# A change to a kernel

A Trainium2 kernel in Tile for eight cores. Each change is traced through the code before it is run; then its result is given, and at the end why.

## The inputs

From the reference program:

~~~python
kernel_name = 'mk_flamingo_gated_d1_seqx_r8_b3f39c'
~~~

The reference program's inputs, by name, type and shape, before any split over the cores:

~~~text
x: bfloat16 [16, 128, 256]
ctx_2048: bfloat16 [16, 128, 256]
g_xattn: bfloat16 [1]
g_ffn: bfloat16 [1]
L0_xattn_ssm_kernel: bfloat16 [16, 256]
L0_xattn_D: bfloat16 [16]
L0_ffn_w_router: bfloat16 [256, 32]
L0_ffn_corr_bias: bfloat16 [32]
L0_ffn_gate_w: bfloat16 [32, 256, 176]
L0_ffn_up_w: bfloat16 [32, 256, 176]
L0_ffn_down_w: bfloat16 [32, 176, 256]
L0_ffn_sh_gate_w: bfloat16 [256, 352]
L0_ffn_sh_up_w: bfloat16 [256, 352]
L0_ffn_sh_down_w: bfloat16 [352, 256]
~~~

## The kernel

This version passes the check below. Lines that stand in the diff are not repeated here, as marked.

~~~python
import numpy as np
import concourse.bass as bass
from concourse import mybir
from concourse.kernels.custom_comms.operand import get_peer_info
from concourse.libnrt import PhysicalAddress, logical_to_physical_core_id
dt = mybir.dt
ALU = mybir.AluOpType
ACT = mybir.ActivationFunctionType
AX = mybir.AxisListType
ET = mybir.EngineType
F32, F32R, BF16, F16, I32 = dt.float32, dt.float32r, dt.bfloat16, dt.float16, dt.int32
E, M, H = 32, 176, 256
EPS = 1e-5
SKIP = 64
ALLC = ("core_a", "core_b", "hbm")
def input_shard_spec():
    return {
        "x": (None, ALLC, None),
        "ctx_2048": (None, ALLC, None),
        "L0_xattn_ssm_kernel": (ALLC, None),
        "L0_xattn_D": (ALLC,),
    }
# ... lines 23 to 46 stand in the diff
    ):
        kpad = cp.tile([2, 384], BF16, name="kpad")
# ... lines 49 to 79 stand in the diff
        nc.sync.dma_start(out=shg[:], in_=ins["L0_ffn_sh_gate_w"].rearrange("(p k) m -> p k m", k=2))
# ... lines 81 to 215 stand in the diff
        pr = sp.tile([128, 16, 6], F32, name="pr")
        nc.vector.tensor_tensor(pr[:, :, 0:3], s4[:, :, 0:3], s4[:, :, 1:4], ALU.add)
        nc.vector.tensor_tensor(pr[:, :, 3:5], s4[:, :, 0:2], s4[:, :, 2:4], ALU.add)
        nc.vector.tensor_tensor(pr[:, :, 5:6], s4[:, :, 0:1], s4[:, :, 3:4], ALU.add)
        gs = sp.tile([128, 16], F32, name="gs")
        nc.vector.tensor_reduce(gs[:], pr[:], AX.X, ALU.max)
        m8 = sp.tile([128, 2, 8], F32, name="m8")
        for h in range(2):
            nc.vector.max(m8[:, h], gs[:, 8 * h:8 * h + 8])
        low = sp.tile([128, 16], F32, name="low")
        nc.vector.tensor_tensor(low[:].rearrange("p (h g) -> p h g", h=2), gs[:].rearrange("p (h g) -> p h g", h=2), m8[:, :, 3:4].broadcast_to([128, 2, 8]), ALU.is_lt)
        mk = sp.tile([128, 2, E], F32, name="mk")
        nc.vector.scalar_tensor_tensor(mk[:].rearrange("p h (g f) -> p (h g) f", f=4), low[:].unsqueeze(2).broadcast_to([128, 16, 4]), -1e30, s4, ALU.mult, ALU.add)
        m6 = sp.tile([128, 2, 8], F32, name="m6")
        for h in range(2):
# ... lines 231 to 257 stand in the diff
            g_ = wp.tile([128, 2, 2, M], BF16, name=f"gw{c}")
            u_ = wp.tile([128, 2, 2, M], BF16, name=f"uw{c}")
            d_ = wp.tile([128, 3, H], BF16, name=f"dw{c}")
            gw.append(g_); uw.append(u_); dw.append(d_)
            for s in range(2):
                slot = offs[0:1, 2 * c + s:2 * c + s + 1]
                o = nc.values_load(slot, engines=(ET.SP,), skip_runtime_bounds_check_because=why)
                op = nc.values_load(slot, engines=(ET.Pool,), skip_runtime_bounds_check_because=why)
                def ld(eng, dst, src):
                    eng.dma_start(out=dst, in_=src, bounds_check="skip_entire_dma")
                for t_, nm_ in ((g_, "L0_ffn_gate_w"), (u_, "L0_ffn_up_w")):
# ... lines 269 to 345 stand in the diff
                def mask(r):
                    return get_peer_info(peer(r), peer(0)).peer_dma_mask
                r = arm.logical % 8
# ... lines 349 to 359 stand in the diff
~~~

## The check

Each version is built for the chip and then run in the instruction-level simulator with its race detector on. The run must end, and the outputs must be finite and agree with the reference within bounds. A version can fail by a data race, a semaphore race, a deadlock, NaN or inf, wrong values, a read of memory that it has not written, or a refusal by the build. The simulator fills memory that was never written with NaN and refuses most reads of bytes that still belong to an earlier tile. Tile gives a tile its slot at its first write; tiles of one tag take their slots in the order in which the code first writes them, while other ready work may be reordered; a deadlock over slots is found when the kernel is built. The race detector takes semaphore waits and drains, with what follows from them, as order. Queue order serves between TensorE's matmuls and transposes, except in the row-tile case below; on another engine it does not order a compute instruction's write after an earlier compute instruction's read, whatever the distance. It also counts as data races, when nothing orders them, two engines on one PSUM bank and 32-partition quadrant, reads included; two matmuls from different row tiles of one tiling mode into one bank and quadrant; and two Pool instructions in which different Q7 cores both read or both write the same 16 partitions, the cores being counted from each operand's start partition. A wait on an engine's compute instruction covers its earlier compute instructions. Most reads of SBUF or PSUM bytes last written under another tensor's name are refused, padding included.

## Change 1, to the kernel above

~~~diff
--- before.py
+++ after.py
@@ -23,24 +23,29 @@
 def sub(ap, offset, dims):
     return bass.AP(ap.tensor, ap.offset + offset, [list(ap.ap[0])] + [list(d) for d in dims])
 def constants():
+    import ml_dtypes
     eye = np.eye(128, dtype=np.float32)
-    tri = np.triu(np.ones((128, 128), np.float32), 1)
-    iota = np.broadcast_to(np.arange(32, dtype=np.float32), (128, 32))
-    ev = np.broadcast_to(np.arange(128, dtype=np.float32)[:, None], (128, 2))
-    import ml_dtypes
-    return np.concatenate([eye, eye[:, ::-1], tri, iota, ev], axis=1).astype(ml_dtypes.bfloat16)
+    desc = np.broadcast_to(SKIP - np.arange(E, dtype=np.float32), (128, E))
+    col = (SKIP - np.arange(128, dtype=np.float32))[:, None]
+    first = np.concatenate([eye, eye[:, ::-1]], axis=1)
+    second = np.concatenate([desc, np.concatenate([col, col], axis=1)], axis=1)
+    return first.astype(ml_dtypes.bfloat16), second.astype(ml_dtypes.bfloat16)
 def kernel(tc, ins, outs):
+    with tc.manual_schedule():
+        emit(tc, ins, outs)
+def emit(tc, ins, outs):
     nc = tc.nc
     x, ctx = ins["x"], ins["ctx_2048"]
     out = outs[0]
-    cst_np = constants()
-    cst_d = nc.inline_tensor(cst_np, name="consts")
-    gat = nc.dram_tensor("gathered", [16, 128, 256], BF16)
+    c1_np, c2_np = constants()
+    c1_d = nc.inline_tensor(c1_np, name="consts1")
+    c2_d = nc.inline_tensor(c2_np, name="consts2")
+    gats = [nc.dram_tensor(f"gathered{r}", [16, 16, 256], BF16) for r in range(1, 8)]
     with (
         tc.sbuf_pool(name="const", bufs=1) as cp,
         tc.sbuf_pool(name="wts", bufs=1) as wp,
         tc.sbuf_pool(name="work", bufs=1) as sp,
-        tc.sbuf_pool(name="ring", bufs=3) as rp,
+        tc.sbuf_pool(name="ring", bufs=4) as rp,
         tc.psum_pool(name="big", bufs=4) as pg,
         tc.psum_pool(name="small", bufs=2) as pt,
         tc.psum_pool(name="accs", bufs=1) as pa,
@@ -49,31 +54,31 @@
         nc.vector.memset(kpad[:], 0.0)
         warm = cp.tile([128, 512], BF16, name="warm")
         nc.vector.memset(warm[:], 0.0)
+        epsc = cp.tile([128, 1], F32, name="epsc")
+        nc.vector.memset(epsc[:], EPS)
+        c1 = cp.tile([128, 256], BF16, name="c1")
+        c2 = cp.tile([128, E + 2], BF16, name="c2")
         xs = sp.tile([128, 2, 256], BF16, name="xs")
+        xr = sp.tile([128, 2, 256], BF16, name="xr")
         cs = sp.tile([128, 2, 256], BF16, name="cs")
-        cst = cp.tile([128, cst_np.shape[1]], BF16, name="cst")
-        nc.sync.dma_start(out=cs[:, 0], in_=ctx[:, 0:8, :])
-        nc.scalar.dma_start(out=cst[:], in_=cst_d[:, :])
+        nc.scalar.dma_start(out=c1[:], in_=c1_d[:, :])
+        nc.sync.dma_start(out=cs[:], in_=ctx.rearrange("b (g r) l -> (b g) r l", r=2))
         nc.sync.dma_start(out=kpad[:, 127:383], in_=ins["L0_xattn_ssm_kernel"][:, :])
-        nc.scalar.dma_start(out=xs[:, 0], in_=x[:, 0:8, :])
-        nc.sync.dma_start(out=cs[:, 1], in_=ctx[:, 8:16, :])
-        nc.scalar.dma_start(out=xs[:, 1], in_=x[:, 8:16, :])
+        nc.sync.dma_start(out=xs[:], in_=x.rearrange("b (g r) l -> (b g) r l", r=2))
         dsk = cp.tile([128, 2], BF16, name="dsk")
         nc.gpsimd.dma_start(out=dsk[:], in_=ins["L0_xattn_D"][:].partition_broadcast(128))
         gx = cp.tile([128, 2], BF16, name="gx")
         nc.gpsimd.dma_start(out=gx[:, 0:1], in_=ins["g_xattn"][:].partition_broadcast(128))
         nc.gpsimd.dma_start(out=gx[:, 1:2], in_=ins["g_ffn"][:].partition_broadcast(128))
-        bias = cp.tile([128, E], BF16, name="bias")
-        nc.gpsimd.dma_start(out=bias[:], in_=ins["L0_ffn_corr_bias"][:].partition_broadcast(128))
-        wr = cp.tile([128, 2, E], BF16, name="wr")
-        nc.gpsimd.dma_start(out=wr[:], in_=ins["L0_ffn_w_router"].rearrange("(p k) e -> p k e", k=2))
-        idb, flip, tri = cst[:, 0:128], cst[:, 128:256], cst[:, 256:384]
-        iota, ev = cst[:, 384:416], cst[:, 416:417]
+        idb, flip = c1[:, 0:128], c1[:, 128:256]
+        desc, col = c2[:, 0:E], c2[:, E:E + 1]
         hank = cp.tile([128, 2, 256], BF16, name="hank")
         toep = cp.tile([128, 2, 256], F32R, name="toep")
         for h in range(2):
             src = kpad[h:h + 1, :]
             nc.sync.dma_start(out=hank[:, h], in_=bass.AP(src.tensor, src.offset, [list(src.ap[0]), [1, 128], [1, 256]]))
+        for h in range(2):
+            nc.sync.dma_start(out=xr[:, h], in_=x[:, 8 * h:8 * h + 8, :])
         shg = wp.tile([128, 2, 352], BF16, name="shg")
         shu = wp.tile([128, 2, 352], BF16, name="shu")
         shd = wp.tile([128, 3, H], BF16, name="shd")
@@ -81,135 +86,198 @@
         nc.sync.dma_start(out=shu[:], in_=ins["L0_ffn_sh_up_w"].rearrange("(p k) m -> p k m", k=2))
         for b, (o, w) in enumerate(((0, 112), (112, 128), (240, 112))):
             nc.sync.dma_start(out=shd[0:w, b], in_=ins["L0_ffn_sh_down_w"][o:o + w])
-        epsc = cp.tile([128, 1], F32, name="epsc")
-        nc.vector.memset(epsc[:], EPS)
+        def warmup(n):
+            for _ in range(n):
+                w_ = pg.tile([128, 512], F32, name="gu")
+                nc.tensor.matmul(w_[:], warm[:, 0:128], warm[:], start=True, stop=True)
         dum = cp.tile([128, 1], F32, name="dum")
-        nc.scalar.activation(dum[:], epsc[:], ACT.Silu)
+        nc.scalar.activation(dum[:], epsc[:], ACT.Sqrt)
+        warmup(7)
+        kt = sp.tile([128, 2, 256], BF16, name="kt")
+        qt = sp.tile([128, 2, 256], F32, name="qt")
+        def transposed(dst, src, dtype, ident):
+            tp = pt.tile([128, 2, 2, 128], dtype, name="tp")
+            for c in range(2):
+                for r in range(2):
+                    nc.tensor.transpose(tp[:, c, r], src[:, r, 128 * c:128 * c + 128], ident)
+            for c in range(2):
+                nc.scalar.copy(dst[:, c].rearrange("s (p r) -> s r p", r=2), tp[:, c])
+        transposed(kt, cs, BF16, idb)
+        warmup(3)
+        mv = sp.tile([128, 2, 2], F32, name="mv")
+        for r in range(2):
+            st = sp.tile([128, 6], F32, name=f"st{r}")
+            nc.vector.bn_stats(st[:], xs[:, r])
+            nc.vector.bn_aggr(mv[:, r], st[:])
+        sd = sp.tile([128, 2], F32, name="sd")
+        nc.scalar.activation(sd[:].unsqueeze(2), mv[:, :, 1:2], ACT.Sqrt, bias=epsc[:])
+        rs = sp.tile([128, 2], F32, name="rs")
+        nc.vector.reciprocal(rs[:], sd[:])
+        nm = sp.tile([128, 2], F32, name="nm")
+        nc.vector.scalar_tensor_tensor(nm[:].unsqueeze(2), mv[:, :, 0:1], -1.0, rs[:].unsqueeze(2), ALU.mult, ALU.mult)
         idf = cp.tile([128, 128], F32, name="idf")
         nc.gpsimd.tensor_copy(idf[:], idb)
+        kvs = [[sp.tile([128, 1024], F32R, name=f"kv{h}{c}") for c in range(2)] for h in range(2)]
+        def head_cols(t, c, h):
+            return t[:, c].rearrange("s (b h i) -> s b h i", h=2, i=8)[:, :, h]
+        def make_kv(eng, h, c):
+            k3 = head_cols(kt, c, h)
+            eng.tensor_tensor(
+                kvs[h][c][:].rearrange("p (i b j) -> p i b j", i=8, j=8),
+                k3.rearrange("p b i -> p i b").unsqueeze(3).broadcast_to([128, 8, 16, 8]),
+                k3.unsqueeze(1).broadcast_to([128, 8, 16, 8]),
+                ALU.mult,
+            )
+        make_kv(nc.vector, 0, 0)
+        make_kv(nc.gpsimd, 0, 1)
+        q = sp.tile([128, 2, 256], F32, name="q")
+        for r in range(2):
+            nc.scalar.activation(q[:, r], xs[:, r], ACT.Identity, bias=nm[:, r:r + 1], scale=rs[:, r:r + 1])
+        def make_toep(h):
+            tt = pt.tile([128, 256], F32, name="tp")
+            nc.tensor.matmul(tt[:], flip, hank[:, h], start=True, stop=True)
+            nc.vector.scalar_tensor_tensor(toep[:, h, 0:128], idb, dsk[:, h:h + 1], tt[:, 0:128], ALU.mult, ALU.add)
+            nc.scalar.copy(toep[:, h, 128:256], tt[:, 128:256])
+        make_toep(0)
+        warmup(2)
+        transposed(qt, q, F32, idf[:])
+        ys, ps = {}, {}
+        def conv(h, t):
+            for n in range(2):
+                sl = slice(512 * n, 512 * n + 512)
+                y = pg.tile([128, 512], F32, name="gu")
+                for s in range(t + 1):
+                    o = 128 * (t - s)
+                    nc.tensor.matmul(y[:], toep[:, h, o:o + 128], kvs[h][s][:, sl], start=(s == 0), stop=(s == t))
+                ys[h, t, n] = y
+        def times_q(h, t, n, via_pool=False):
+            if (h, t) not in ps:
+                ps[h, t] = sp.tile([128, 1024], F32R, name=f"p{h}{t}")
+            y, p = ys[h, t, n], ps[h, t]
+            q3 = head_cols(qt, t, h).rearrange("p b i -> p i b")[:, 4 * n:4 * n + 4]
+            eng = nc.vector
+            if via_pool:
+                yc = sp.tile([128, 512], F32, name=f"yc{h}{t}{n}")
+                nc.scalar.copy(yc[:], y[:])
+                y, eng = yc, nc.gpsimd
+            eng.tensor_tensor(
+                p[:, 512 * n:512 * n + 512].rearrange("p (i b j) -> p i b j", i=4, j=8),
+                y[:].rearrange("p (i b j) -> p i b j", i=4, j=8),
+                q3.unsqueeze(3).broadcast_to([128, 4, 16, 8]),
+                ALU.mult,
+            )
+        x1p = [pa.tile([128, 256], F32, name=f"x1p{h}") for h in range(2)]
+        def sum_heads(h, t, n):
+            for i in range(4 * n, 4 * n + 4):
+                nc.tensor.matmul(x1p[h][:, 128 * t:128 * t + 128], ps[h, t][:, 128 * i:128 * i + 128], idr[:], start=False, stop=(i == 7 and t == 1))
+        def residual(h):
+            nc.tensor.matmul(x1p[h][:], idb, xr[:, h], start=True, stop=False)
+        conv(0, 0)
+        times_q(0, 0, 0)
+        times_q(0, 0, 1)
+        make_toep(1)
+        make_kv(nc.vector, 1, 0)
+        conv(0, 1)
+        tg = cp.tile([128, 2], F32, name="tg")
+        nc.scalar.activation(tg[:], gx[:], ACT.Tanh)
         idr = cp.tile([128, 128], F32R, name="idr")
-        nc.gpsimd.tensor_copy(idr[:], idb)
+        nc.gpsimd.tensor_scalar(idr[:], idb, tg[:, 0:1], None, ALU.mult)
+        nc.scalar.activation(dum[:], epsc[:], ACT.Sqrt)
+        make_kv(nc.gpsimd, 1, 1)
+        times_q(0, 1, 0)
+        times_q(0, 1, 1)
+        residual(0)
+        sum_heads(0, 0, 0)
+        sum_heads(0, 0, 1)
+        conv(1, 0)
+        sum_heads(0, 1, 0)
+        sum_heads(0, 1, 1)
+        bias = cp.tile([128, E], BF16, name="bias")
+        wr = cp.tile([128, 2, E], BF16, name="wr")
+        nc.gpsimd.dma_start(out=wr[:], in_=ins["L0_ffn_w_router"].rearrange("(p k) e -> p k e", k=2))
+        nc.gpsimd.dma_start(out=bias[:], in_=ins["L0_ffn_corr_bias"][:].partition_broadcast(128))
+        nc.gpsimd.dma_start(out=c2[:], in_=c2_d[:, :])
+        times_q(1, 0, 0)
+        times_q(1, 0, 1, via_pool=True)
         idh = cp.tile([128, 128], F16, name="idh")
         nc.gpsimd.tensor_copy(idh[:], idb)
-        neg = cp.tile([128, 1], BF16, name="neg")
-        nc.gpsimd.memset(neg[:], -float(SKIP))
-        one = cp.tile([128, 1], BF16, name="one")
-        nc.gpsimd.memset(one[:], 1.0)
+        onem = cp.tile([128, 128], BF16, name="onem")
+        nc.gpsimd.memset(onem[:], 1.0)
         comb = sp.tile([128, 2, 128], BF16, name="comb")
         nc.gpsimd.memset(comb[:], 0.0)
         bias2 = cp.tile([128, E], F32, name="bias2")
         nc.gpsimd.tensor_scalar(bias2[:], bias[:], 2.0, None, ALU.mult)
-        tg = cp.tile([128, 2], F32, name="tg")
+        colf = cp.tile([128, 1], F32, name="colf")
+        nc.gpsimd.tensor_copy(colf[:], col)
+        conv(1, 1)
         x1s = sp.tile([128, 2, 256], F32, name="x1s")
         xn = sp.tile([128, 2, 256], F16, name="xn")
-        kts, qts = [], []
-        for h in range(2):
-            kt = sp.tile([128, 2, 128], BF16, name=f"kt{h}")
-            tp = pt.tile([128, 256], BF16, name="tp")
-            for c in range(2):
-                nc.tensor.transpose(tp[:, 128 * c:128 * c + 128], cs[:, h, 128 * c:128 * c + 128], idb)
-            nc.scalar.copy(kt[:].rearrange("p c f -> p (c f)"), tp[:])
-            kts.append(kt)
-        mv = sp.tile([128, 2, 2], F32, name="mv")
-        for h in range(2):
-            st = sp.tile([128, 6], F32, name=f"st{h}")
-            nc.vector.bn_stats(st[:], xs[:, h])
-            nc.vector.bn_aggr(mv[:, h], st[:])
-        ve = sp.tile([128, 2], F32, name="ve")
-        nc.vector.tensor_scalar(ve[:].unsqueeze(2), mv[:, :, 1:2], EPS, None, ALU.add)
-        gi = sp.tile([128, 2], I32, name="gi")
-        nc.vector.tensor_scalar(gi[:], ve[:].bitcast(I32), 1, None, ALU.logical_shift_right)
-        rs = sp.tile([128, 2], F32, name="rs")
-        nc.vector.tensor_scalar(rs[:].bitcast(I32), gi[:], -1, 0x5F3759DF, ALU.mult, ALU.add)
-        nt = sp.tile([128, 2], F32, name="nt")
-        for _ in range(3):
-            nc.gpsimd.tensor_tensor(nt[:], rs[:], rs[:], ALU.mult)
-            nc.gpsimd.tensor_tensor(nt[:], nt[:], ve[:], ALU.mult)
-            nc.gpsimd.tensor_scalar(nt[:], nt[:], -0.5, 1.5, ALU.mult, ALU.add)
-            nc.gpsimd.tensor_tensor(rs[:], rs[:], nt[:], ALU.mult)
-        nm = sp.tile([128, 2], F32, name="nm")
-        nc.gpsimd.tensor_tensor(nm[:].unsqueeze(2), mv[:, :, 0:1], rs[:].unsqueeze(2), ALU.mult)
-        nc.gpsimd.tensor_scalar(nm[:], nm[:], -1.0, None, ALU.mult)
-        kvs = []
-        for h in range(2):
-            kv = []
-            for c in range(2):
-                v = sp.tile([128, 1024], F32R, name=f"kv{h}{c}")
-                k3 = kts[h][:, c].rearrange("p (b i) -> p b i", i=8)
-                (nc.gpsimd if (h, c) == (1, 1) else nc.vector).tensor_tensor(
-                    v[:].rearrange("p (i b j) -> p i b j", i=8, j=8),
-                    k3.rearrange("p b i -> p i b").unsqueeze(3).broadcast_to([128, 8, 16, 8]),
-                    k3.unsqueeze(1).broadcast_to([128, 8, 16, 8]),
-                    ALU.mult,
-                )
-                kv.append(v)
-            kvs.append(kv)
-        for h in range(2):
-            tt = pt.tile([128, 256], F32, name="tp")
-            nc.tensor.matmul(tt[:], flip, hank[:, h], start=True, stop=True)
-            nc.vector.scalar_tensor_tensor(toep[:, h, 0:128], idb, dsk[:, h:h + 1], tt[:, 0:128], ALU.mult, ALU.add)
-            nc.scalar.copy(toep[:, h, 128:256], tt[:, 128:256])
-        for h in range(2):
-            q = sp.tile([128, 256], F32, name=f"q{h}")
-            nc.scalar.activation(q[:], xs[:, h], ACT.Identity, bias=nm[:, h:h + 1], scale=rs[:, h:h + 1])
-            qt = sp.tile([128, 2, 128], F32, name=f"qt{h}")
-            tp = pt.tile([128, 256], F32, name="tp")
-            for c in range(2):
-                nc.tensor.transpose(tp[:, 128 * c:128 * c + 128], q[:, 128 * c:128 * c + 128], idf[:])
-            nc.scalar.copy(qt[:].rearrange("p c f -> p (c f)"), tp[:])
-            qts.append(qt)
-        nc.scalar.activation(tg[:], gx[:], ACT.Tanh)
-        nc.scalar.activation(dum[:], tg[:, 0:1], ACT.Square)
-        nc.scalar.activation(dum[:], dum[:], ACT.Sqrt)
+        xnt = sp.tile([128, 2, 256], F16, name="xnt")
         sd2 = sp.tile([128, 2], F32, name="sd2")
         rs2 = sp.tile([128, 2], F32, name="rs2")
-        for h in range(2):
-            kv = kvs[h]
-            x1p = pa.tile([128, 256], F32, name=f"x1p{h}")
-            for t in range(2):
-                p = rp.tile([128, 1024], F32R, name="p")
-                for n in range(2):
-                    sl = slice(512 * n, 512 * n + 512)
-                    y = pg.tile([128, 512], F32, name="gu")
-                    for s in range(t + 1):
-                        o = 128 * (t - s)
-                        nc.tensor.matmul(y[:], toep[:, h, o:o + 128], kv[s][:, sl], start=(s == 0), stop=(s == t))
-                    q3 = qts[h][:, t].rearrange("p (b i) -> p i b", i=8)[:, 4 * n:4 * n + 4]
-                    nc.vector.tensor_tensor(
-                        p[:, sl].rearrange("p (i b j) -> p i b j", i=4, j=8),
-                        y[:].rearrange("p (i b j) -> p i b j", i=4, j=8),
-                        q3.unsqueeze(3).broadcast_to([128, 4, 16, 8]),
-                        ALU.mult,
-                    )
-                for i in range(8):
-                    lhs = p[:, 128 * i:128 * i + 128]
-                    nc.tensor.matmul(x1p[:, 128 * t:128 * t + 128], lhs, idr[:], start=(i == 0), stop=(i == 7))
-            nc.vector.scalar_tensor_tensor(x1s[:, h], x1p[:], tg[:, 0:1], xs[:, h], ALU.mult, ALU.add)
+        mv2 = [sp.tile([128, 2], F32, name=f"mv2{h}") for h in range(2)]
+        def norm_stats(h):
             st = sp.tile([128, 6], F32, name=f"st2{h}")
-            nc.vector.bn_stats(st[:], x1s[:, h])
-            mv2 = sp.tile([128, 2], F32, name=f"mv2{h}")
-            nc.vector.bn_aggr(mv2[:], st[:])
-            nc.scalar.activation(sd2[:, h:h + 1], mv2[:, 1:2], ACT.Sqrt, bias=epsc[:])
+            nc.vector.bn_stats(st[:], x1p[h][:])
+            nc.vector.bn_aggr(mv2[h][:], st[:])
+            nc.scalar.activation(sd2[:, h:h + 1], mv2[h][:, 1:2], ACT.Sqrt, bias=epsc[:])
+        def norm_apply(h):
             nc.vector.reciprocal(rs2[:, h:h + 1], sd2[:, h:h + 1])
-            nc.vector.tensor_scalar(xn[:, h], x1s[:, h], mv2[:, 0:1], rs2[:, h:h + 1], ALU.subtract, ALU.mult)
-        nc.scalar.activation(dum[:], sd2[:, 1:2], ACT.Silu)
-        xnt = sp.tile([128, 2, 256], F16, name="xnt")
-        combT = sp.tile([128, 256], BF16, name="combT")
-        sel = sp.tile([128, 32], BF16, name="sel")
-        offs = sp.tile([1, 33], I32, name="offs")
-        for h in range(2):
+            nc.vector.tensor_scalar(xn[:, h], x1p[h][:], mv2[h][:, 0:1], rs2[:, h:h + 1], ALU.subtract, ALU.mult)
+        def norm_transpose(h):
             tp = pt.tile([128, 2, 128], F16, name="tp")
             for k in range(2):
                 nc.tensor.transpose(tp[:, k], sub(xn[:], h * 256 + k, [[2, 128]]), idh[:])
-            (nc.scalar.copy if h == 0 else nc.vector.tensor_copy)(xnt[:, :, 128 * h:128 * h + 128], tp[:])
+            return tp
         lg = pt.tile([128, 2, E], F32, name="tp")
-        for h in range(2):
+        def logits(h):
             for k in range(2):
                 nc.tensor.matmul(lg[:, h], xnt[:, k, 128 * h:128 * h + 128], wr[:, k], start=(k == 0), stop=(k == 1))
+        times_q(1, 1, 0)
+        norm_stats(0)
+        times_q(1, 1, 1)
+        residual(1)
+        sum_heads(1, 0, 0)
+        sum_heads(1, 1, 0)
+        sum_heads(1, 0, 1)
+        norm_apply(0)
+        sum_heads(1, 1, 1)
+        tp0 = norm_transpose(0)
+        nc.scalar.copy(xnt[:, :, 0:128], tp0[:])
+        logits(0)
+        norm_stats(1)
+        nc.scalar.activation(dum[:], sd2[:, 1:2], ACT.Silu)
+        norm_apply(1)
+        tp1 = norm_transpose(1)
+        nc.vector.tensor_copy(xnt[:, :, 128:256], tp1[:])
+        logits(1)
         th = sp.tile([128, 2, E], F32, name="th")
         nc.scalar.activation(th[:], lg[:], ACT.Tanh, scale=0.5)
         sc = sp.tile([128, 2, E], F32, name="sc")
         nc.gpsimd.tensor_scalar(sc[:], th[:], 0.5, 0.5, ALU.mult, ALU.add)
+        for h in range(2):
+            nc.scalar.copy(x1s[:, h], x1p[h][:])
+        acc = [pa.tile([128, 256], F32, name=f"x1p{h}") for h in range(2)]
+        def gate_up(w, lhs):
+            gu = pg.tile([128, 512], F32, name="gu")
+            for f, g in ((0, 0), (256, 1)):
+                for k in range(2):
+                    nc.tensor.matmul(gu[0:w, f:f + 256], lhs(g, k), xnt[:, k], start=(k == 0), stop=(k == 1))
+            sil = rp.tile([128, 256], BF16, name="sil")
+            nc.scalar.activation(sil[0:w], gu[0:w, 0:256], ACT.Silu)
+            return gu, sil
+        def down_mm(a, w, rows, first, last):
+            for h in range(2):
+                nc.tensor.matmul(acc[h][:], a[0:w, 128 * h:128 * h + 128], rows, start=first, stop=last)
+        pending = []
+        for b, (o, w) in enumerate(((0, 112), (112, 128), (240, 112))):
+            gu, sil = gate_up(w, lambda g, k: (shg, shu)[g][:, k, o:o + w])
+            up = rp.tile([128, 256], BF16, name="up")
+            nc.scalar.copy(up[0:w], gu[0:w, 256:512])
+            a = sp.tile([128, 256], BF16, name=f"sha{b}")
+            nc.gpsimd.tensor_tensor(a[0:w], up[0:w], sil[0:w], ALU.mult)
+            pending.append((a, w, shd[0:w, b]))
+        closing = pending.pop()
         sfc = sp.tile([128, 2, E], F32, name="sfc")
         nc.vector.tensor_tensor(sfc[:], th[:], bias2[:].unsqueeze(1).broadcast_to([128, 2, E]), ALU.add)
         s4 = sfc[:].rearrange("p h (g f) -> p (h g) f", f=4)
@@ -231,27 +299,41 @@
             nc.vector.max(m6[:, h], mk[:, h])
         for h in range(2):
             nc.vector.scalar_tensor_tensor(comb[:, h, 0:E], mk[:, h], m6[:, h, 5:6], sc[:, h], ALU.is_ge, ALU.mult)
-        oc = pt.tile([128, 40], F32, name="tp")
-        for h in range(2):
-            nc.tensor.matmul(oc[:, 0:1], comb[:, h], one[:], start=(h == 0), stop=(h == 1))
-        act = sp.tile([128, 1], BF16, name="act")
-        nc.vector.tensor_scalar(act[:], oc[:, 0:1], 0.0, None, ALU.is_gt)
-        actf = sp.tile([128, 1], F32, name="actf")
-        nc.vector.tensor_scalar(actf[:], oc[:, 0:1], 0.0, None, ALU.is_gt)
-        ps = pt.tile([128, 1], F32, name="tp")
-        nc.tensor.matmul(ps[:], tri, act[:], start=True, stop=True)
-        pos = sp.tile([128, 1], F32, name="pos")
-        nc.vector.tensor_copy(pos[:], ps[:])
-        nc.vector.tensor_scalar(sel[:], iota, pos[:], actf[:], ALU.is_equal, ALU.mult)
-        ob = pt.tile([128, 40], F32, name="tp")
-        nc.tensor.matmul(ob[:, 0:32], ev.broadcast_to([128, 128]), sel[:], start=True, stop=False)
-        nc.tensor.matmul(ob[:, 0:32], neg[:].broadcast_to([128, 128]), sub(sel[:], 0, [[2, 16], [0, 2]]), start=False, stop=True)
-        nc.tensor.matmul(ob[:, 32:33], one[:].broadcast_to([128, 128]), act[:], start=True, stop=True)
-        nc.vector.tensor_scalar(offs[:], ob[0:1, 0:33], float(SKIP), None, ALU.add)
-        tp = pt.tile([128, 2, 128], BF16, name="tp")
-        for h in range(2):
-            nc.tensor.transpose(tp[:, h], comb[:, h], idb)
-        nc.scalar.copy(combT[:].rearrange("p (h t) -> p h t", h=2), tp[:])
+        oc = pt.tile([128, E], F32, name="tp")
+        for h in range(2):
+            nc.tensor.matmul(oc[:], onem[:], comb[:, h, 0:E], start=(h == 0), stop=(h == 1))
+        combT = sp.tile([128, 256], BF16, name="combT")
+        tpc = pt.tile([128, 2, 128], BF16, name="tp")
+        for h in range(2):
+            nc.tensor.transpose(tpc[:, h], comb[:, h], idb)
+        nc.scalar.copy(combT[:].rearrange("p (h t) -> p h t", h=2), tpc[:])
+        key = sp.tile([128, 4, E], F32, name="key")
+        val = sp.tile([128, E], F32, name="val")
+        sel = sp.tile([128, E], BF16, name="sel")
+        offs = sp.tile([1, E], I32, name="offs")
+        fill = sp.tile([1, E], F32, name="fill")
+        cnt = sp.tile([1, E], F32, name="cnt")
+        num = sp.tile([1, 1], F32, name="num")
+        numi = sp.tile([1, 1], I32, name="numi")
+        nc.vector.scalar_tensor_tensor(key[:, 0], oc[:], 0.0, desc, ALU.is_gt, ALU.mult)
+        for r in range(4):
+            sl = slice(8 * r, 8 * r + 8)
+            v = val[:, sl]
+            nc.vector.max(v, key[:, r])
+            v2 = val[0:1, sl].rearrange("p (c s) -> p s c", s=2)
+            f2 = fill[:, sl].rearrange("p (c s) -> p s c", s=2)
+            o2 = offs[:, sl].rearrange("p (c s) -> p s c", s=2)
+            nc.vector.tensor_scalar(o2[:, 0], v2[:, 0], -1.0, float(SKIP), ALU.mult, ALU.add)
+            nc.vector.scalar_tensor_tensor(f2[:, 1], v2[:, 1], 0.0, v2[:, 0], ALU.is_equal, ALU.mult)
+            nc.vector.tensor_tensor(f2[:, 0], f2[:, 1], v2[:, 1], ALU.add)
+            nc.vector.tensor_scalar(o2[:, 1], f2[:, 0], -1.0, float(SKIP), ALU.mult, ALU.add)
+            nc.vector.tensor_scalar(sel[:, sl], v, colf[:], None, ALU.is_equal)
+            if r == 0:
+                nc.vector.tensor_scalar(cnt[:], key[0:1, 0], 0.0, None, ALU.is_gt)
+                nc.vector.tensor_reduce(num[:], cnt[:], AX.X, ALU.add)
+                nc.vector.tensor_copy(numi[:], num[:])
+            if r < 3:
+                nc.vector.match_replace(key[:, r + 1], v, key[:, r], 0.0)
         why = "slots past the last used pair hold an index out of bounds on purpose: their load is skipped"
         gw, uw, dw = [], [], []
         for c in range(16):
@@ -269,77 +351,76 @@
                     ld(nc.sync, t_[:, s].rearrange("p k m -> p (k m)"), ins[nm_][bass.ds(o, 1)].rearrange("e (p k) m -> (e p) (k m)", k=2))
                 rows = lambda v: ins["L0_ffn_down_w"][bass.ds(v, 1)].rearrange("e m h -> (e m) h")
                 if s == 0:
-                    ld(nc.sync, d_[0:112, 0], rows(o)[0:112])
+                    if c % 2:
+                        ld(nc.sync, d_[0:112, 0], rows(o)[0:112])
+                    else:
+                        ld(nc.gpsimd, d_[0:112, 0], rows(op)[0:112])
                     ld(nc.gpsimd, d_[0:64, 1], rows(op)[112:176])
                 else:
                     ld(nc.gpsimd, d_[64:128, 1], rows(op)[0:64])
                     ld(nc.gpsimd, d_[0:112, 2], rows(op)[64:176])
-        nexp = nc.values_load(offs[0:1, 32:33], engines=(ET.PE, ET.Activation, ET.DVE), min_val=SKIP, max_val=SKIP + E)
-        acc = [pa.tile([128, 256], F32, name=f"x1p{h}") for h in range(2)]
-        def block(w, lhs, mults):
-            gu = pg.tile([128, 512], F32, name="gu")
-            for f, g in ((0, 0), (256, 1)):
-                for k in range(2):
-                    nc.tensor.matmul(gu[0:w, f:f + 256], lhs(g, k), xnt[:, k], start=(k == 0), stop=(k == 1))
-            sil = rp.tile([128, 256], BF16, name="sil")
-            nc.scalar.activation(sil[0:w], gu[0:w, 0:256], ACT.Silu)
-            a = rp.tile([128, 256], BF16, name="a")
-            nc.vector.tensor_tensor(a[0:w], gu[0:w, 256:512], sil[0:w], ALU.mult)
-            if mults:
-                a2 = rp.tile([128, 256], BF16, name="a2")
-                for lo, hi, m in mults:
-                    nc.vector.tensor_tensor(a2[lo:hi], a[lo:hi], m[lo:hi], ALU.mult)
-                a = a2
-            return a
-        def down_mm(a, w, rows, first, last):
-            for h in range(2):
-                nc.tensor.matmul(acc[h][:], a[0:w, 128 * h:128 * h + 128], rows, start=first, stop=last)
-        def routed(c):
-            gm = rp.tile([128, 2, 2, 64], BF16, name="gm")
-            um = rp.tile([128, 2, 2, 64], BF16, name="um")
-            for dst, src in ((gm, gw[c]), (um, uw[c])):
-                nc.scalar.copy(dst[:], sub(src[:], 112, [[176, 2], [240, 2], [1, 64]]))
+        def combine_rows(c):
             cbp = pt.tile([128, 2, 256], F32, name="tp")
-            cbs = rp.tile([128, 2, 256], BF16, name="cbs")
             for s in range(2):
                 g = 2 * c + s
                 nc.tensor.matmul(cbp[:, s], sel[:, g:g + 1].broadcast_to([128, 128]), combT[:], start=True, stop=True)
+            cbs = rp.tile([128, 2, 256], BF16, name="cbs")
             nc.scalar.copy(cbs[:], cbp[:])
-            raw, mid = (gw[c], uw[c]), (gm, um)
+            return cbs
+        started = [False]
+        def flush(queue, keep):
+            while len(queue) > keep:
+                a, w, rows = queue.pop(0)
+                down_mm(a, w, rows, not started[0], False)
+                started[0] = True
+        def routed(c, queue, cbs, more):
+            raw = (gw[c], uw[c])
+            mid = [rp.tile([128, 2, 2, 64], BF16, name=f"mid{g}") for g in range(2)]
+            nxt = None
             for b, (w, lhs, mults) in enumerate((
-                (112, lambda g, k: raw[g][:, 0, k, 0:112], ((0, 112, cbs[:, 0]),)),
-                (112, lambda g, k: raw[g][:, 1, k, 64:176], ((0, 112, cbs[:, 1]),)),
-                (128, lambda g, k: mid[g][:, k].rearrange("p s m -> p (s m)"), ((0, 64, cbs[:, 0]), (64, 128, cbs[:, 1]))),
+                (112, lambda g, k: raw[g][:, 0, k, 0:112], ((0, 112, 0),)),
+                (112, lambda g, k: raw[g][:, 1, k, 64:176], ((0, 112, 1),)),
+                (128, lambda g, k: mid[g][:, k].rearrange("p s m -> p (s m)"), ((0, 64, 0), (64, 128, 1))),
             )):
-                a = block(w, lhs, mults)
-                down_mm(a, w, dw[c][0:w, (0, 2, 1)[b]], False, False)
-        hold = sp.tile([128, 256], BF16, name="hold")
-        for b, (o, w) in enumerate(((0, 112), (112, 128), (240, 112))):
-            a = block(w, lambda g, k: (shg, shu)[g][:, k, o:o + w], None)
-            if b < 2:
-                down_mm(a, w, shd[0:w, b], b == 0, False)
-            else:
-                nc.vector.tensor_copy(hold[0:w], a[0:w])
-        for c in range(6):
-            routed(c)
-        def rest(groups):
-            if groups:
-                with tc.If(nexp > SKIP + 2 * groups[0][0]):
-                    for c in groups[0]:
-                        routed(c)
-                    rest(groups[1:])
-        rest([[6], [7], [8], [9], [10, 11], [12, 13, 14, 15]])
-        down_mm(hold, 112, shd[0:112, 2], False, True)
+                gu, sil = gate_up(w, lhs)
+                a = rp.tile([128, 256], BF16, name="a")
+                nc.vector.tensor_tensor(a[0:w], gu[0:w, 256:512], sil[0:w], ALU.mult)
+                a2 = rp.tile([128, 256], BF16, name="a2") if c < 5 else sp.tile([128, 256], BF16, name=f"a2_{c}_{b}")
+                for lo, hi, s in mults:
+                    nc.vector.tensor_tensor(a2[lo:hi], a[lo:hi], cbs[lo:hi, s], ALU.mult)
+                if b == 0:
+                    for g in range(2):
+                        nc.scalar.copy(mid[g][:], sub(raw[g][:], 112, [[176, 2], [240, 2], [1, 64]]))
+                flush(queue, 1)
+                queue.append((a2, w, dw[c][0:w, (0, 2, 1)[b]]))
+                if b == 1 and more:
+                    nxt = combine_rows(c + 1)
+            return nxt
+        cbs = combine_rows(0)
+        sure = 6
+        for c in range(sure):
+            cbs = routed(c, pending, cbs, c + 1 < sure)
+        nexp = nc.values_load(numi[0:1, 0:1], engines=(ET.PE, ET.Activation, ET.DVE), min_val=0, max_val=E)
+        def rest(groups, queue):
+            if not groups:
+                flush(queue, 0)
+                return
+            with tc.If(nexp > 2 * groups[0][0]) as cmp:
+                mine = list(queue)
+                cb = combine_rows(groups[0][0])
+                for c in groups[0]:
+                    cb = routed(c, mine, cb, c != groups[0][-1])
+                rest(groups[1:], mine)
+            with cmp.Else():
+                flush(list(queue), 0)
+        rest([[6], [7], [8], [9], [10, 11], [12, 13, 14, 15]], pending)
+        down_mm(*closing, False, True)
         fin = [sp.tile([128, 256], BF16, name=f"fin{h}") for h in range(2)]
         for h in range(2):
             nc.vector.scalar_tensor_tensor(fin[h][:], acc[h][:], tg[:, 1:2], x1s[:, h], ALU.mult, ALU.add)
-        for _ in range(16):
-            w_ = pg.tile([128, 512], F32, name="gu")
-            nc.tensor.matmul(w_[:], warm[:, 0:128], warm[:], start=True, stop=True)
-        gap = gat[:, :, :]
-        with tc.collective(replica_groups=[list(range(8))], shared_outs=[gap], sems=1) as cc:
-            (recv,) = cc.sems
-            for arm in tc.SwitchCoreId([ET.Pool, ET.SP], n=128):
+        gaps = [g[:, :, :] for g in gats]
+        with tc.collective(replica_groups=[list(range(8))], shared_outs=gaps, sems=7) as cc:
+            for arm in tc.SwitchCoreId([ET.Pool, ET.SP, ET.Activation], n=128):
                 chip = arm.logical - arm.logical % 8
                 def peer(r):
                     return PhysicalAddress.from_phys(logical_to_physical_core_id(chip + r))
@@ -349,11 +430,11 @@
                 if r:
                     to = peer(0)
                     for h in range(2):
-                        row = 16 * r + 8 * h
-                        cc.remote_dma(gap[:, row:row + 8, :], fin[h][:], remote_sem=recv, pid=to.pnc, routing_id=to.rid, dma_engine_mask=mask(r))
+                        cc.remote_dma(gaps[r - 1][:, 8 * h:8 * h + 8, :], fin[h][:], remote_sem=cc.sems[r - 1], pid=to.pnc, routing_id=to.rid, dma_engine_mask=mask(r))
                 else:
                     for h in range(2):
                         nc.sync.dma_start(out=out[:, 8 * h:8 * h + 8, :], in_=fin[h][:])
                     cc.wait_entry_barrier(synchronizes=[])
-                    cc.wait_inc(recv, sum(2 * mask(k).bit_count() for k in range(1, 8)), acquire=[gap])
-                    nc.sync.dma_start(out=out[:, 16:128, :], in_=gap[:, 16:128, :])
+                    for k in range(1, 8):
+                        cc.wait_inc(cc.sems[k - 1], 2 * mask(k).bit_count(), acquire=[gaps[k - 1]])
+                        (nc.scalar if k % 2 else nc.sync).dma_start(out=out[:, 16 * k:16 * k + 16, :], in_=gaps[k - 1])
~~~

### Trace

1. The hunks in order.
- `constants`: two bf16 arrays, `eye|flip` [128,256] and `desc|col` [128,34].
- `kernel`: body under `tc.manual_schedule()`; seven `gathered{r}` DRAM tensors; ring 3 to 4 buffers.
- Loads: `xs`, `cs` as (b g) r l; a new `xr` per head; `c2`, `wr`, `bias` arrive late.
- Front end: `transposed`, `make_kv`, `conv`, `times_q`, `sum_heads`, `residual`. PSUM tags are `gu` (4), `tp` (2), `x1p0/1` (1 each).
- Norm: statistics come straight from `x1p`; `x1s` is copied later.
- Shared expert: moved earlier, multiplied on Pool, one block held as `closing`.
- Slots: `max`/`match_replace` rounds fill `offs`, `sel`, `numi`.
- Routed part: a queue of delayed `down_mm`, nested If/Else.
- Exchange: seven semaphores, Activation added.

2. Layout. Partition p = 8b+g, row 2g+r. `transposed` stores at column 2p+r = 16b+2g+r, that is 16b+row. `head_cols` splits this as (b, h, i): column 16b+8h+i is row 8h+i, which is head h as in `x[:, 8*h:8*h+8, :]`. For b=3, g=5, r=1: p=29, column 59 = 48+8+3, so h=1, i=3, row 11 = 2*5+1. The layout agrees. `make_kv` writes (i,b,j), and `times_q` takes (i,b) from the same split.

3. Could the residual carry the wrong factor? `residual` does `idb.T @ xr[:, h]` with start=True over all 256 columns. `sum_heads` adds `p.T @ idr` without start. `idr` is `idb` times `tg[:, 0:1]`, so each term is scaled by tanh(g). The old code computed `x1p*tg + xs`, which is the same sum. The start clears the bank once, and nothing starts again in x1p0 or x1p1 before the group ends. For h=1 the order (0,0),(1,0),(0,1),(1,1) puts stop at t=1, i=7, last. Rounding `tg` to F32R is small beside the F16 `xn`.

4. First norm. `sd = sqrt(var + eps)` uses `epsc`, memset earlier; `nm = -mean*rs`, with shapes [128,2,1] throughout. Each r has its own statistics from `xs[:, r]`, used for `q[:, r]`. The bit-trick path disappears with all its readers.

5. `gu` slots under program order. `conv(0,0)` takes two, read by `times_q(0,0,*)`, which is emitted before `conv(0,1)`. `conv(1,0)` comes after `times_q(0,1,*)`, and `conv(1,1)` after `times_q(1,0,*)`. At most two or so wait for readers, below four. Warm-up tiles have no readers. `via_pool` copies PSUM to `yc` on ScalarE first, so Pool sees SBUF only; the Trainium skill's PSUM page bars Pool from PSUM, and this is respected.

6. `tp` slots. `lg` is declared early but first written in `logits(0)`, after `tp0`. Then `tp1` needs a slot: `tp0` was copied out before `logits(0)`, so slots are `lg` plus `tp1`. `lg` ends at `th`. Then come `oc`, `tpc` and the `cbp` tiles. `oc` is read by the `key` instruction, emitted before `cbp`. No cycle. The largest tiles, F32 [2,2,128] and [2,256], are 2048 bytes, one bank. Banks: 4+2+2 = 8.

7. `acc` reuses names x1p0/x1p1. The last old readers are `norm_apply` and `nc.scalar.copy(x1s[:, h], ...)`, both before the first `flush`. ACT and DVE reads of one x1p bank are the same tensor, which Tile serializes.

8. Slot selection. `oc` sums nonnegative weights; key = 64-e where used, else 0. Values are distinct, so `max` yields ascending experts, and `match_replace` with 0.0 removes eight. Replacing a zero with zero is harmless. Pair (v0,v1)=(40,0): o0=24; f1=40, f0=40, o1=24, a duplicate with finite weights. Pair (40,39): f1=0, f0=39, o1=25. Pair (0,0): both 64, load skipped. An unused slot gives `sel` = 1 at partition 64, since `col` is 0 there. Does that add a weight? `combT` row 64 is column 64 of `comb`, memset to 0 and never written past E. The product is 0. All integers are exact in bf16.

9. Unwritten weights: a group past the last used pair would read unloaded tiles. Groups and the six sure trips are as before, with `nexp > 2*c` equal to the old `nexp > SKIP + 2c`; the slot order is equal too. A change would require a different expert count, and step 3 makes that unlikely. `d_[0:112,0]` for even c now uses `op`, the Pool value, on Pool.

10. Queue. `pending` starts [sha0, sha1]. c=0,b=0: a2 written, sha0 flushed, a2 appended. b=1: sha1 flushed. From then on, writing one a2 leaves two unread, so three live against four. From c=5 the names are unique in `sp`, so no ring slot is pending across an If. Trip c=5 leaves a2_5_1 and a2_5_2; the true branch flushes copies via `mine`, the Else flushes `list(queue)`. Each path runs each entry once; the empty list flushes all; `closing` stops the group. `mid` is written after b=0 and read at b=2. `cbs` is at most two live. First flush has start=True for both heads, and sha0 covers all 128x256 outputs.

11. Space: weights 73,984 bytes; `sp` about 70 KB (`kv` and `p` 32 KB, a2 names 17 KB); ring 16 KB; constants about 8 KB. Some 170 KB against 208.

12. Late inputs: `colf`, `bias2`, `onem`, `idh` and `comb` are written on Pool before their readers. `desc` is first read after the `c2` load. `hank` reads columns up to 382 of 384. The a2 halves at 64:128 have both inputs in the same quadrant.

13. Exchange. Core r sends two DMAs into `gaps[r-1]`, both incrementing `sems[r-1]`; core 0 waits for `2*mask(k).bit_count()` on it. Each semaphore has one sender and one full-count wait. Output rows 16k..16k+15 are disjoint. The copies on `nc.scalar` or `nc.sync` are tied to the wait by `acquire=[gaps[k-1]]`; Activation is now in `SwitchCoreId`. Which engine executes `wait_inc` is not printed; the Trainium skill does not say.

14. Weighing: no step reached a failure. The riskiest accesses are the scalar-queue reads of `gaps`, closed by `acquire=[gaps[k-1]]`, and the delayed a2 reads across branches, closed by the `name=f"a2_{c}_{b}"` tiles. What stays open is nested If/Else under manual scheduling. The forecast is a pass.

Verdict before the run: it passes the check (chance of passing: 75 in 100).

### Result

The version passed the check.

## Why change 1 passed

A near version deadlocked:

~~~text
concourse.bass_interp.DeadlockException: Deadlock detected!
Tile a2_1199 (needed by I-1182, BassTileConditionalBlock from kernel.py::408) is waiting for a slot of tag 'a2' (without tag= or offset=, a tile's tag is its name) of pool 'ring' (bufs=4); all of that tag's slots are held by a2_1102, a2_1115, a2_1164, a2_1177.
If the tiles on a line above must be live at the same time, raise bufs= for their tag or give some of them another tag.
Core 0, ins I-2441, BassTileRelease from test.py::544 deadlocked waiting for instruction I-1203, InstMatmult from kernel.py::271 to complete in instruction I-2441
[cut]
~~~

From that version to this one:

~~~diff
--- before.py
+++ after.py
@@ -386,5 +386,5 @@
                 a = rp.tile([128, 256], BF16, name="a")
                 nc.vector.tensor_tensor(a[0:w], gu[0:w, 256:512], sil[0:w], ALU.mult)
-                a2 = rp.tile([128, 256], BF16, name="a2")
+                a2 = rp.tile([128, 256], BF16, name="a2") if c < 5 else sp.tile([128, 256], BF16, name=f"a2_{c}_{b}")
                 for lo, hi, s in mults:
                     nc.vector.tensor_tensor(a2[lo:hi], a[lo:hi], cbs[lo:hi, s], ALU.mult)
~~~

The place most likely to break is the delayed queue. `flush(queue, 1)` leaves two `a2` tiles unread when `c = 5` ends, and both arms of the `If` read them: the true arm through `mine = list(queue)`, the other through `flush(list(queue), 0)`. Each nested group but the last also hands two tiles to its own inner block. A slot frees only after all of a tile's readers.

In the near version every one of these tiles is a ring `a2`, and `ring` has `bufs=4`. Its message says so: `a2_1199`, needed by a `BassTileConditionalBlock`, waits while four `a2` tiles hold every slot. Likely two are the carried tiles and two come from inside the arm. The waiting tile is then part of the block whose completion would free the carried ones.

The line that keeps this version right is `if c < 5 else sp.tile([128, 256], BF16, name=f"a2_{c}_{b}")`. The last ring pair, from `c = 4`, is flushed during trips `b = 0` and `b = 1` of `c = 5`, before any `If`. Every tile carried into an arm has its own tag. The rule on slots comes from the message and the stated check; the live ranges come from the code.

The trace in hindsight. The forecast was right. Step 10 decided it: three ring `a2` tiles live against four in straight-line code, and "From c=5 the names are unique in `sp`, so no ring slot is pending across an If." It identified the protecting line, though it did not work out how four slots would run out without it.

The recounts agree: 73,984 bytes of weights, 16,384 of ring, 33 named tiles of 512 bytes.

Step 13 left open who executes `wait_inc`. By default nothing does; later accesses of `gaps[k-1]` wait for the count, so its conclusion stands. Step 14's doubt about nested If/Else is settled for the check by the pass. Step 9 rested partly on an assumed unchanged expert count. A chip run of this version: not run.

To carry over. When a change delays the reads of pool tiles through a queue that crosses nested `If`/`Else` blocks, count for the tag of those tiles the ones carried into each block plus those first written inside it: if they fit in `bufs`, or have tags of their own as here, the carried tiles cannot starve an inner block of slots.
